# Column norms of the normalised inputs moved from the scalar engine to accumulated matmuls, with the row split between engines adjusted

A Trainium2 kernel in raw Bass, reviewed for correctness before it was run.

## The reference

~~~python
import numpy as np
import jax
import jax.numpy as jnp
def _softmax(x, axis=-1):
    return jax.nn.softmax(x, axis=axis)
def _gelu(x):
    return jax.nn.gelu(x, approximate=True)
def _silu(x):
    return jax.nn.silu(x)
def _sigmoid(x):
    return jax.nn.sigmoid(x)
def _layernorm(x, axis=-1, eps=1e-05):
    m = jnp.mean(x, axis=axis, keepdims=True)
    v = jnp.var(x, axis=axis, keepdims=True)
    return (x - m) / jnp.sqrt(v + eps)
def _scatter_add(tgt, idx, src, axis=0):
    return tgt.at[idx].add(src)
def _segment_sum(src, seg, n):
    return jax.ops.segment_sum(src, seg, n)
kernel_name = 'mk_gnn_ffn_d1_gnn_r8_de1b23'
def setup_inputs(seed: int=0):
    np.random.seed(seed)
    _w = jnp.asarray
    def _rec_inputs():
        import jax
        import jax.numpy as jnp
        _gk = jax.random.key(seed)
        x = -0.0003713 + 1 * jax.random.normal(jax.random.fold_in(_gk, 1), (6250, 256), jnp.float32)
        _s = jax.random.randint(jax.random.fold_in(_gk, 2), (50000,), 0, 6250, jnp.int32)
        _d = jax.random.randint(jax.random.fold_in(_gk, 3), (50000,), 0, 6250, jnp.int32)
        _loop = jnp.arange(6250, dtype=jnp.int32)
        src = jnp.concatenate([_s, _d, _loop])
        dst = jnp.concatenate([_d, _s, _loop])
        _o = jnp.argsort(dst, stable=True)
        src = src[_o]
        dst = dst[_o]
        edge_weight = jax.random.uniform(jax.random.fold_in(_gk, 12), (106250,), jnp.float32, 0.0, 0.999998)
        return (x, src, dst, edge_weight)
    x, src, dst, edge_weight = _rec_inputs()
    def _L0_gnn_setup():
        import jax, jax.numpy as jnp
        import numpy as np
        THR_A = 0.1
        THR_W = 0.1
        N, M, F_IN, F_OUT = (6250, 50000, 256, 256)
        key = jax.random.key(seed)
        k1, k2, k3, k4, k5, k6 = jax.random.split(key, 6)
        x = jax.random.normal(k1, (N, F_IN), dtype=jnp.float32)
        edge_index = jax.random.randint(k2, (2, M), 0, N, dtype=jnp.int64)
        edge_weight = jax.random.uniform(k3, (M,), dtype=jnp.float32)
        node_lock = jax.random.randint(k4, (1000,), 0, N, dtype=jnp.int64)
        W = jax.random.normal(k5, (F_OUT, F_IN), dtype=jnp.float32) / np.sqrt(F_IN)
        b = jax.random.normal(k6, (F_OUT,), dtype=jnp.float32) * 0.01
        return {'x': x, 'edge_index': edge_index, 'edge_weight': edge_weight, 'node_lock': node_lock, 'W': W, 'b': b}
    _L0_gnn_all = _L0_gnn_setup()
    _L0_gnn_in = {k: v for k, v in _L0_gnn_all.items() if k in ('node_lock', 'W', 'b')}
    del _L0_gnn_all
    def _L0_ffn_setup():
        import jax, jax.numpy as jnp
        import numpy as np
        E = 8
        K = 2
        D = 256
        H = 512
        DOUT = 256
        EPS = 1e-05
        key = jax.random.key(seed)
        ks = jax.random.split(key, 9)
        s = 0.02
        return {'x': jax.random.normal(ks[0], (4, 1024, D), jnp.float32), 'gamma': 1.0 + 0.05 * jax.random.normal(ks[1], (D,), jnp.float32), 'beta': 0.05 * jax.random.normal(ks[2], (D,), jnp.float32), 'Wr': 0.01 * jax.random.normal(ks[3], (D, E), jnp.float32), 'br': jnp.zeros((E,), jnp.float32), 'W1': s * jax.random.normal(ks[4], (E, D, H), jnp.float32), 'b1': s * jax.random.normal(ks[5], (E, H), jnp.float32), 'W2': s * jax.random.normal(ks[6], (E, H, DOUT), jnp.float32), 'b2': s * jax.random.normal(ks[7], (E, DOUT), jnp.float32)}
    _L0_ffn_all = _L0_ffn_setup()
    _L0_ffn_in = {k: v for k, v in _L0_ffn_all.items() if k in ('gamma', 'beta', 'Wr', 'br', 'W1', 'b1', 'W2', 'b2')}
    del _L0_ffn_all
    return {'x': x, 'src': src, 'dst': dst, 'edge_weight': edge_weight, 'L0_gnn_node_lock': _L0_gnn_in['node_lock'], 'L0_gnn_W': _L0_gnn_in['W'], 'L0_gnn_b': _L0_gnn_in['b'], 'L0_ffn_gamma': _L0_ffn_in['gamma'], 'L0_ffn_beta': _L0_ffn_in['beta'], 'L0_ffn_Wr': _L0_ffn_in['Wr'], 'L0_ffn_br': _L0_ffn_in['br'], 'L0_ffn_W1': _L0_ffn_in['W1'], 'L0_ffn_b1': _L0_ffn_in['b1'], 'L0_ffn_W2': _L0_ffn_in['W2'], 'L0_ffn_b2': _L0_ffn_in['b2']}
def reference(x, src, dst, edge_weight, L0_gnn_node_lock, L0_gnn_W, L0_gnn_b, L0_ffn_gamma, L0_ffn_beta, L0_ffn_Wr, L0_ffn_br, L0_ffn_W1, L0_ffn_b1, L0_ffn_W2, L0_ffn_b2):
    import jax
    import jax.numpy as jnp
    def _L0_gnn_ref(x, edge_index, edge_weight, node_lock, W, b):
        import jax, jax.numpy as jnp
        import numpy as np
        THR_A = 0.1
        THR_W = 0.1
        N, M, F_IN, F_OUT = (6250, 50000, 256, 256)
        n, f_in = x.shape
        norm_node_in = jnp.linalg.norm(x, axis=0)
        norm_all_in = jnp.linalg.norm(norm_node_in) / f_in
        thr_wi = THR_W * norm_all_in / norm_node_in
        W_pruned = jnp.where(jnp.abs(W) < thr_wi[None, :], 0.0, W)
        W_eff = jnp.where(norm_all_in > 1e-08, W_pruned, W)
        h = x @ W_eff.T
        src, dst = (edge_index[0], edge_index[1])
        locked = jnp.zeros((n,), dtype=bool).at[node_lock].set(True)
        lock = locked[dst] | (src == dst)
        msg = edge_weight[:, None] * h[src]
        norm_feat_msg = jnp.linalg.norm(msg, axis=1)
        norm_all_msg = jnp.sum(norm_feat_msg) / msg.shape[0]
        mask0 = (norm_feat_msg < THR_A * norm_all_msg) & ~lock
        msg = jnp.where(mask0[:, None], 0.0, msg)
        out = jax.ops.segment_sum(msg, dst, num_segments=n) + b
        return out
    def _L0_ffn_ref(x, gamma, beta, Wr, br, W1, b1, W2, b2):
        import jax, jax.numpy as jnp
        import numpy as np
        E = 8
        K = 2
        D = 256
        H = 512
        DOUT = 256
        EPS = 1e-05
        mu = jnp.mean(x, axis=-1, keepdims=True)
        var = jnp.mean(jnp.square(x - mu), axis=-1, keepdims=True)
        xn = (x - mu) * jax.lax.rsqrt(var + EPS) * gamma + beta
        logits = jnp.einsum('bsd,de->bse', xn, Wr) + br
        top_vals, top_idx = jax.lax.top_k(logits, K)
        w = jax.nn.softmax(top_vals, axis=-1)
        w_full = jnp.einsum('bsk,bske->bse', w, jax.nn.one_hot(top_idx, E, dtype=w.dtype))
        y = jnp.zeros(x.shape[:-1] + (DOUT,), x.dtype)
        for e in range(E):
            h = jax.nn.gelu(jnp.einsum('bsd,dh->bsh', xn, W1[e]) + b1[e], approximate=False)
            y_e = jnp.einsum('bsh,hd->bsd', h, W2[e]) + b2[e]
            y = y + y_e * w_full[..., e, None]
        return y
    edge_index = jnp.stack([src, dst])
    x = x + _L0_gnn_ref(_layernorm(x, axis=-1), edge_index, edge_weight, L0_gnn_node_lock, L0_gnn_W, L0_gnn_b)
    x = x + _L0_ffn_ref(_layernorm(x, axis=-1)[None], L0_ffn_gamma, L0_ffn_beta, L0_ffn_Wr, L0_ffn_br, L0_ffn_W1, L0_ffn_b1, L0_ffn_W2, L0_ffn_b2)[0]
    return x
_drawn_inputs = setup_inputs
def setup_inputs(seed=0):
    import zlib
    import numpy as np
    out = dict(_drawn_inputs(seed))
    spreads = {'L0_ffn_br': (0.0, 0.376)}
    factors = {'L0_gnn_b': 8.0,
     'L0_ffn_gamma': 8.0,
     'L0_ffn_beta': 8.0,
     'L0_ffn_Wr': 3.778,
     'L0_ffn_W1': 2.728,
     'L0_ffn_b1': 31.573,
     'L0_ffn_b2': 8.0}
    for name, (base, spread) in spreads.items():
        noise = np.random.default_rng([zlib.crc32(name.encode()), seed]).standard_normal(out[name].shape)
        drawn = base * np.exp(spread * noise) if base else spread * noise
        out[name] = jnp.asarray(drawn.astype(out[name].dtype))
    for name, factor in factors.items():
        out[name] = (out[name] * factor).astype(out[name].dtype)
    return out
~~~

## The kernel before

This version passed the check below.

Parts that the change does not touch are left out, as marked.

~~~python
from contextlib import ExitStack
import concourse.bass as bass
from concourse import mybir
ALU = mybir.AluOpType
ACT = mybir.ActivationFunctionType
AX = mybir.AxisListType
F32 = mybir.dt.float32
I32 = mybir.dt.int32
BF16 = mybir.dt.bfloat16
P = 128
GROUP = 7
PACK = 8
PACKS = 5
AHEAD = 3
BATCH = 16
EPS = 1e-5
BIG = 65536.0
class Chain:
    def __init__(self, engine, sem, base=0):
        self.engine, self.sem, self.base, self.n = engine, sem, base, 0
    def __call__(self, instruction):
        self.n += 1
        instruction.then_inc(self.sem, 1)
        self.engine.wait_ge(self.sem, self.base + self.n)
def gnn_moe_kernel(nc, x, src, dst, edge_weight, node_lock, W, b, gamma, beta, Wr, br, W1, b1, W2, b2, out):
    N, D = x.shape
    E, = src.shape
    NLOCK, = node_lock.shape
    EXPERTS, _, H = W1.shape
    KC = D // P
    HC = H // P
    WINDOWS = -(-N // P)
    GROUPS = WINDOWS // GROUP
    TAIL = N - (WINDOWS - 1) * P
    DUMMY = WINDOWS
    SLOTS_W = WINDOWS + 1
    NOWHERE = SLOTS_W * P - 1
    TILES = -(-E // P)
    ROWGROUPS = -(-TILES // P)
    BATCHES = -(-TILES // BATCH)
    TCOLS = BATCHES * BATCH
    STEPS = 880
    assert STEPS >= TILES + WINDOWS and STEPS % (PACKS * PACK) == 0
    ITERS = STEPS // (PACKS * PACK)
    ROUNDS = -(-(TILES * WINDOWS) // STEPS)
    TAB = STEPS + AHEAD * PACK
    FTILES = 2 * WINDOWS + EXPERTS
    REGION = (WINDOWS + 1) * P
    IDLE = EXPERTS * REGION
    SPARE = IDLE + EXPERTS * P
    SLOT_ROWS = SPARE + 2 * P
    LTILES = -(-NLOCK // P)
    HROW = D + 1
    assert BATCHES % 2 == 0 and BATCHES > 6 * GROUPS + 2 and LTILES <= 8 and WINDOWS % GROUP == 0 and TILES < ROWGROUPS * P and FTILES % 2 == 0
    h_dram = nc.dram_tensor("h_rows", (WINDOWS * P, HROW), F32).ap()
    lock_dram = nc.dram_tensor("lock_row", (WINDOWS, P), F32).ap()
    xs_dram = nc.dram_tensor("slot_inputs", (SLOT_ROWS, D), F32).ap()
    ys_dram = nc.dram_tensor("slot_outputs", (FTILES * P, D), F32).ap()
    with ExitStack() as ctx:
        def sb(name, shape, dt=F32):
            return ctx.enter_context(nc.sbuf_tensor(name, shape, dt))
        def sem(name):
            return ctx.enter_context(nc.semaphore(name))
# ... lines 64 to 77 left out
        ps = ctx.enter_context(nc.psum_tensor("ps", [P, 8, 512], F32))
# ... lines 79 to 91 left out
        with ExitStack() as c1:
            def sb1(name, shape, dt=F32):
                return c1.enter_context(nc.sbuf_tensor(name, shape, dt))
            def sem1(name):
                return c1.enter_context(nc.semaphore(name))
            RP = ROWGROUPS * P
# ... lines 98 to 103 left out
            WT = sb1("WT", [P, KC, D])
            srcI = lockrow[:, 3 * RP + KC * D:3 * RP + KC * D + TCOLS].bitcast(I32)
            absw = lockrow[:, 3 * RP + KC * D + TCOLS:3 * RP + KC * D + 2 * TCOLS]
            acol = sb1("acol", [P, TCOLS], BF16)
            bcol = sb1("bcol", [P, TCOLS], BF16)
            w_parts = sb1("w_parts", [P, 3, TCOLS], BF16)
            lockcol = sb1("lockcol", [P, 3, 8])
            lockcol_i = sb1("lockcol_i", [P, 8], I32)
            diag = lockrow[:, 0:2 * RP].rearrange("p (m g e) -> p m g e", m=2, g=ROWGROUPS)
            mnmx = sb1("mnmx", [P, 2, ROWGROUPS])
            cand = lockrow[:, 2 * RP:3 * RP]
            oneB = spare[:, 0:BATCH * P].bitcast(BF16).rearrange("p (s b t) -> p s b t", s=2, t=BATCH)
            oneA = sb1("oneA", [P, 2, WINDOWS, BATCH], BF16)
            partA = sb1("partA", [P, 2, 3, WINDOWS, BATCH], BF16)
            iota_t = spare[:, BATCH * P:BATCH * P * 3 // 2].bitcast(BF16).rearrange("p (b t) -> p b t", t=BATCH)
            lockhist = sb1("lockhist", [P, P])
            norms = sb1("norms", [P, WINDOWS])
            small = sb1("small", [P, 4])
            cleared = sem1("cleared")
            consts = sem1("consts")
# ... lines 124 to 134 left out
            with nc.Block() as block:
                @block.gpsimd
                def _(pool):
# ... lines 138 to 140 left out
                    nc.gpsimd.memset(lock_i[:, :], NOWHERE)
                    nc.gpsimd.memset(lockrow[:, DUMMY * P:], 0.0)
                    nc.gpsimd.memset(xnT[:, :, WINDOWS * P:], 0.0)
                    nc.gpsimd.memset(acc[:, WINDOWS - 1:SLOTS_W, :], 0.0).then_inc(cleared, 1)
                    nc.gpsimd.memset(ident[:, :], 0.0).then_inc(v1, 1)
                    nc.gpsimd.memset(ones[:, :], 1.0).then_inc(v1, 1)
                    nc.gpsimd.memset(eps_col[:, :], EPS)
                    nc.gpsimd.iota(iota_row[:, :], [[1, TAB]], base=0, channel_multiplier=0,
                                   allow_small_or_imprecise_dtypes=True)
                    nc.gpsimd.iota(pid[:, :], [[1, 1]], base=0, channel_multiplier=1,
                                   allow_small_or_imprecise_dtypes=True)
                    nc.gpsimd.iota(winlo[:, :], [[P, 2]], base=0, channel_multiplier=P,
                                   allow_small_or_imprecise_dtypes=True)
                    pool.wait_ge(v1, 2)
                    nc.gpsimd.affine_select(out=ident[:, :], in_=ident[:, :], compare_op=ALU.not_equal, fill=1.0,
                                            base=0, pattern=[[-1, P]], channel_multiplier=1)
                    nc.gpsimd.affine_select(out=before[:, :], in_=ones[:, :], compare_op=ALU.is_gt, fill=0.0,
# ... lines 158 to 185 left out
                def _(pe):
                    pe.wait_ge(consts, 1)
                    for a, ready in ((0, 2), (1, 1), (2, 0)):
# ... lines 189 to 192 left out
                        for g in range(ROWGROUPS):
                            last = pe.transpose(psf[:, a * 1024 + g * P:a * 1024 + (g + 1) * P],
                                                rows_f[:, a, g, :], ident[:, :])
                        last.then_inc(turned, 1)
                    pe.wait_ge(rows_float, 3)
                    pe.transpose(ps[:, 6, 0:8], lock_f[:, :], ident[0:8, 0:8]).then_inc(turned, 1)
                    pe.wait_ge(W_in, 16)
                    for k in range(KC):
                        for o in range(KC):
                            last = pe.transpose(ps[:, 7, k * D + o * P:k * D + (o + 1) * P],
                                                wrow[:, o, k * P:(k + 1) * P], ident[:, :])
                    last.then_inc(turned, 1)
                    pe.wait_ge(diag_ready, 1)
                    pe.wait_ge(rec_ready, 2)
                    for m in range(2):
                        for g in range(ROWGROUPS):
                            last = pe.matmul(psf[0:SLOTS_W, m * 1024 + g * P:m * 1024 + (g + 1) * P],
                                             ones[:, 0:SLOTS_W], diag[:, m, g, :], start=True, stop=True)
                    last.then_inc(ranges_up, 1)
                    pe.wait_ge(steps_ready, 1)
                    pe.matmul(ps[0:SLOTS_W, 4, 0:1], before[0:SLOTS_W, 0:SLOTS_W], ntab[0:SLOTS_W, 2:3],
                              start=True, stop=True)
                    pe.matmul(ps[:, 4, 2:3], ones[0:SLOTS_W, :], ntab[0:SLOTS_W, 2:3],
                              start=True, stop=True).then_inc(prefix_ready, 1)
                @block.vector
                def _(dve):
# ... lines 219 to 225 left out
                    dve.wait_ge(rows_float, 3)
                    chain(dve.tensor_reduce(mnmx[:, 0, :], rows_f[:, 1], AX.X, ALU.min))
                    chain(dve.tensor_reduce(mnmx[:, 1, :], rows_f[:, 1], AX.X, ALU.max))
                    dve.wait_ge(consts, 1)
                    for m in range(2):
                        for g in range(ROWGROUPS):
                            last = dve.tensor_scalar(diag[:, m, g, :], ident[:, :], mnmx[:, m, g:g + 1], None, ALU.mult)
                    last.then_inc(diag_ready, 1)
                    dve.wait_ge(turned, 1)
                    dve.tensor_copy(rec[:, :, 0], psf[:, 0:TCOLS]).then_inc(rec_ready, 1)
                    dve.wait_ge(turned, 2)
                    dve.tensor_copy(rec[:, :, 1], psf[:, 1024:1024 + TCOLS]).then_inc(rec_ready, 1)
                    dve.wait_ge(turned, 3)
                    dve.tensor_copy(rec[:, :, 2], psf[:, 2048:2048 + TCOLS]).then_inc(rec_ready, 1)
                    dve.wait_ge(turned, 4)
                    dve.tensor_copy(lockcol[:, 0, :], ps[:, 6, 0:8]).then_inc(rec_ready, 1)
# ... lines 242 to 260 left out
                    wn = slice(0, SLOTS_W)
                    chain(dve.tensor_scalar(cand[wn, 0:TILES], psf[wn, 1024:1024 + TILES], winlo[wn, 0:1], BIG,
                                            ALU.is_lt, ALU.mult))
                    chain(dve.tensor_tensor(cand[wn, 0:TILES], cand[wn, 0:TILES], iota_row[wn, 0:TILES], ALU.add))
                    chain(dve.tensor_reduce(ntab[wn, 0:1], cand[wn, 0:TILES], AX.X, ALU.min))
                    chain(dve.tensor_scalar(ntab[wn, 0:1], ntab[wn, 0:1], float(TILES), None, ALU.min))
                    chain(dve.scalar_tensor_tensor(cand[wn, 0:TILES], psf[wn, 0:TILES], winlo[wn, 1:2],
                                                   iota_row[wn, 1:TILES + 1], ALU.is_lt, ALU.mult))
                    chain(dve.tensor_reduce(ntab[wn, 1:2], cand[wn, 0:TILES], AX.X, ALU.max))
                    chain(dve.tensor_tensor(small[wn, 0:1], ntab[wn, 1:2], ntab[wn, 0:1], ALU.subtract))
                    chain(dve.tensor_scalar(small[wn, 1:2], pid[wn, :], float(WINDOWS), None, ALU.is_lt))
                    chain(dve.tensor_scalar(ntab[wn, 2:3], small[wn, 0:1], 0.0, small[wn, 1:2], ALU.max, ALU.mult))
                    dve.sem_inc(steps_ready, 1)
                    dve.wait_ge(prefix_ready, 1)
                    chain(dve.tensor_copy(ntab[wn, 3:4], ps[wn, 4, 0:1]))
                    chain(dve.tensor_tensor(ntab[wn, 4:5], ntab[wn, 3:4], ntab[wn, 2:3], ALU.add))
                    chain(dve.tensor_tensor(ntab[wn, 5:6], ntab[wn, 0:1], ntab[wn, 3:4], ALU.subtract))
                    chain(dve.tensor_scalar(ntab[wn, 6:7], pid[wn, :], float(-DUMMY), None, ALU.add))
                    chain(dve.tensor_copy(small[:, 2:3], ps[:, 4, 2:3]))
                    chain(dve.tensor_scalar(cand[:, 0:ROUNDS], iota_row[:, 0:ROUNDS], float(STEPS), small[:, 2:3],
                                            ALU.mult, ALU.is_lt))
                    chain(dve.tensor_reduce(small[:, 3:4], cand[:, 0:ROUNDS], AX.X, ALU.add))
                    chain(dve.tensor_scalar(rounds_i[:, 0:1], small[:, 3:4], 1.0, None, ALU.max))
            ACT_NORMS = 5
            xn_ready_dve = sem1("xn_ready_dve")
            xn = tail_region[:, 0:GROUP * D].rearrange("p (w d) -> p w d", w=GROUP)
            std = sb1("std", [P, GROUP])
            var_ready, std_ready = sem1("var_ready"), sem1("std_ready")
            sums_ready, norms_ready = sem1("sums_ready"), sem1("norms_ready")
            stats = sb1("stats", [P, GROUP, 6])
            mv = sb1("mv", [P, GROUP, 2])
            rstd = sb1("rstd", [P, 2, GROUP])
            junk = sb1("junk", [P, D])
            junk_rows = lockrow[:, 0:GROUP * P]
            colsq = sb1("colsq", [P, KC, GROUPS])
            col = sb1("col", [P, 8, KC])
            prune = tail_region[:, 0:2 * KC * D].rearrange("p (m c d) -> p m c d", m=2, c=KC)
            xT = sb1("xT", [P, 3, KC, P])
            def h_slot(j):
                return j % 2 if j < GROUP - 1 else 2
            hrow = tail_region[:, 0:2 * GROUP * HROW].rearrange("p (s w d) -> p s w d", s=2, w=GROUP)
            nsq = sb1("nsq", [P, 2, GROUP])
            xn_ready, xn_turned, xT_saved = sem1("xn_ready"), sem1("xn_turned"), sem1("xT_saved")
            colsum_ready = sem1("colsum_ready")
            v2, v3, v4 = sem1("v2"), sem1("v3"), sem1("v4")
            colsq_ready = sem1("colsq_ready")
            total_ready = sem1("total_ready")
            W_ready = sem1("W_ready")
            one_hots_ready, A_eq, hist_done = sem1("one_hots_ready"), sem1("A_eq"), sem1("hist_done")
            iota_ready, scale_ready = sem1("iota_ready"), sem1("scale_ready")
            lockB = sem1("lockB")
            lock_up, lock_out, lock_back = sem1("lock_up"), sem1("lock_out"), sem1("lock_back")
            xT_slot, h_up, h_down, h_norm, h_out = (sem1("xT_slot"), sem1("h_up"), sem1("h_down"), sem1("h_norm"),
                                                    sem1("h_out"))
            h_free = sem1("h_free")
            sum_up, thr_up = sem1("sum_up"), sem1("thr_up")
            zero_mm = sb1("zero_mm", [P, 3 * WINDOWS], BF16)
            zero_set = sem1("zero_set")
            with nc.Block() as block:
                @block.vector
                def _(dve):
                    chain = Chain(dve, v3)
                    chain(dve.memset(zero_mm[:, :], 0.0))
                    chain(dve.tensor_tensor(oneB[:, 0, :, 0:8], iota_row[:, 0:P].unsqueeze(2).to_broadcast([P, P, 8]),
                                            lockcol[:, 2, :].unsqueeze(1).to_broadcast([P, P, 8]), ALU.is_equal))
                    chain(dve.tensor_tensor(oneA[:, 0, :, 0:8],
                                            iota_row[:, 0:WINDOWS].unsqueeze(2).to_broadcast([P, WINDOWS, 8]),
                                            lockcol[:, 1, :].unsqueeze(1).to_broadcast([P, WINDOWS, 8]),
                                            ALU.is_equal))
                    dve.sem_inc(lockB, 1)
# ... lines 331 to 333 left out
                    def one_hots(at, s, n):
                        across = lambda ap, m: ap.unsqueeze(1).to_broadcast([P, m, BATCH])
                        dve.wait_ge(hist_done, n + 1)
                        dve.tensor_tensor(oneA[:, s], iota_t[:, 0:WINDOWS, :],
# ... lines 338 to 341 left out
                        dve.wait_ge(A_eq, n + 1)
                        dve.tensor_tensor(partA[:, s], oneA[:, s].unsqueeze(1).to_broadcast([P, 3, WINDOWS, BATCH]),
                                          w_parts[:, :, bass.ds(at, BATCH)].unsqueeze(2)
                                          .to_broadcast([P, 3, WINDOWS, BATCH]), ALU.mult).then_inc(one_hots_ready, 1)
                    dve.wait_ge(iota_ready, 1)
                    dve.wait_ge(x_in, 80)
                    with dve.Fori(0, GROUPS) as g:
                        c = Chain(dve, v2, g * 3)
                        for j in range(GROUP):
# ... lines 351 to 354 left out
                        for j in range(GROUP):
                            last = dve.bn_aggr(mv[:, j, :], stats[:, j, :])
                        c(last)
                        dve.sem_inc(var_ready, 1)
                        one_hots(g * (2 * BATCH), 0, g * 2)
                        dve.wait_ge(std_ready, g + 1)
                        c(dve.reciprocal(rstd[:, 0, :], std[:, :]))
                        dve.scalar_tensor_tensor(rstd[:, 1, :], mv[:, :, 0], -1.0, rstd[:, 0, :],
                                                 ALU.mult, ALU.mult).then_inc(scale_ready, 1)
                        dve.wait_ge(xn_turned, (g + 1) * GROUP)
                        for j in range(ACT_NORMS, GROUP):
                            dve.tensor_scalar(xn[:, j, :], acc[:, bass.ds(g * GROUP + j, 1), :]
                                              .rearrange("p a d -> p (a d)"), mv[:, j, 0:1], rstd[:, 0, j:j + 1],
                                              ALU.subtract, ALU.mult).then_inc(xn_ready_dve, 1)
                        one_hots(g * (2 * BATCH) + BATCH, 1, g * 2 + 1)
                    for n in range(2 * GROUPS, 2 * GROUPS + 2):
                        one_hots(n * BATCH, n % 2, n)
                    chain = Chain(dve, v4)
                    dve.wait_ge(colsq_ready, KC * GROUPS)
                    chain(dve.tensor_reduce(col[:, 0, :], colsq[:, :, :], AX.X, ALU.add))
                    dve.sem_inc(colsum_ready, 1)
                    dve.wait_ge(total_ready, 1)
                    chain(dve.tensor_reduce(col[:, 1, 0:1], ps[:, 7, 0:KC], AX.X, ALU.add))
                    dve.sem_inc(sums_ready, 1)
                    dve.wait_ge(norms_ready, 1)
                    chain(dve.reciprocal(col[:, 3, :], col[:, 2, :]))
                    chain(dve.tensor_scalar(col[:, 1, 0:1], col[:, 6, 1:2], 1.0 / D, None, ALU.mult))
                    chain(dve.tensor_scalar(col[:, 4, 0:1], col[:, 1, 0:1], 0.1, None, ALU.mult))
                    chain(dve.tensor_scalar(col[:, 5, :], col[:, 3, :], col[:, 4, 0:1], None, ALU.mult))
                    chain(dve.tensor_scalar(col[:, 6, 0:1], col[:, 1, 0:1], 1e-8, None, ALU.is_gt))
                    chain(dve.scalar_tensor_tensor(prune[:, 0], WT[:, :, :], -1.0, WT[:, :, :], ALU.mult, ALU.max))
                    for k in range(KC):
                        chain(dve.tensor_scalar(prune[:, 1, k, :], prune[:, 0, k, :], col[:, 5, k:k + 1],
                                                col[:, 6, 0:1], ALU.is_lt, ALU.mult))
                    chain(dve.tensor_tensor(prune[:, 0], prune[:, 1], WT[:, :, :], ALU.mult))
                    chain(dve.tensor_tensor(WT[:, :, :], WT[:, :, :], prune[:, 0], ALU.subtract))
                    dve.sem_inc(W_ready, 1)
                    with dve.Fori(0, (BATCHES - 2 * GROUPS) // 2 - 1) as i:
                        for s in range(2):
                            one_hots((i * 2 + (s + 2 * GROUPS + 2)) * BATCH, s, i * 2 + (s + 2 * GROUPS + 2))
                    chain2 = Chain(dve, rows_float, 3)
                    dve.wait_ge(h_down, GROUPS)
                    dve.wait_ge(hist_done, BATCHES + 3)
                    chain2(dve.tensor_tensor(junk[:, 0:3 * WINDOWS].rearrange("p (a w) -> p a w", a=3),
                                             ps[:, 5, 0:3 * WINDOWS].rearrange("p (a w) -> p a w", a=3),
                                             norms[:, :].unsqueeze(1).to_broadcast([P, 3, WINDOWS]), ALU.mult))
                    chain2(dve.tensor_reduce(col[:, 7, 0:1], junk[:, 0:3 * WINDOWS], AX.X, ALU.add))
                    dve.sem_inc(sum_up, 1)
                    dve.wait_ge(thr_up, 1)
                    chain2(dve.tensor_scalar(thr[:, :], ps[:, 7, 4:5], 1.0 / E, 0.1, ALU.mult, ALU.mult))
                @block.tensor
                def _(pe):
                    pe.sem_inc(xn_turned, GROUP)
                    pe.sem_inc(h_up, 1)
                    pe.sem_inc(hist_done, 2)
                    pe.wait_ge(lockB, 1)
                    for t in range(8):
                        last = pe.matmul(ps[0:WINDOWS, 6, 0:P], oneA[:, 0, :, t], oneB[:, 0, :, t],
                                         start=(t == 0), stop=(t == 7))
                    last.then_inc(lock_up, 1)
                    pe.matmul(ps[:, 5, 0:3 * WINDOWS], zero_mm[:, 0:P], zero_mm[:, :], start=True,
                              stop=False, skip_group_check=True)
                    def histogram(n, s):
                        pe.wait_ge(one_hots_ready, n + 1)
                        for t in range(BATCH):
                            last = pe.matmul(ps[:, 5, 0:3 * WINDOWS], oneB[:, s, :, t],
                                             partA[:, s, :, :, t].rearrange("p a w -> p (a w)"),
                                             start=False, stop=False, skip_group_check=True)
                        last.then_inc(hist_done, 1)
                    with pe.Fori(0, GROUPS) as g:
                        histogram(g * 2, 0)
                        for j in range(GROUP):
                            if j < ACT_NORMS:
                                pe.wait_ge(xn_ready, g * ACT_NORMS + j + 1)
                            else:
                                pe.wait_ge(xn_ready_dve, g * (GROUP - ACT_NORMS) + (j - ACT_NORMS) + 1)
                            if j == 0:
                                pe.wait_ge(xT_saved, g * KC + KC)
                            for k in range(KC):
                                last = pe.transpose(psf[:, k * 1024 + j * P:k * 1024 + (j + 1) * P],
                                                    xn[:, j, k * P:(k + 1) * P], ident[:, :])
                            last.then_inc(xn_turned, 1)
                        histogram(g * 2 + 1, 1)
                    for n in range(2 * GROUPS, 2 * GROUPS + 2):
                        histogram(n, n % 2)
                    pe.wait_ge(colsum_ready, 1)
                    pe.matmul(ps[:, 7, 0:KC], ones[:, :], col[:, 0, :], start=True, stop=True).then_inc(total_ready, 1)
                    pe.wait_ge(W_ready, 1)
                    with pe.Fori(0, GROUPS) as g:
                        for j in range(GROUP):
                            pe.wait_ge(xT_slot, g * GROUP + j + 1)
                            pe.wait_ge(h_norm, g * GROUP + j + 1)
                            for k in range(KC):
                                last = pe.matmul(ps[:, 2 + h_slot(j), 0:D], xT[:, h_slot(j), k, :], WT[:, k, :],
                                                 start=(k == 0), stop=(k == KC - 1))
                            last.then_inc(h_up, 1)
                            if j in (1, 3, 5, 6):
                                at = (1, 3, 5, 6).index(j)
                                histogram(g * 4 + (2 * GROUPS + 2 + at), at % 2)
                    with pe.Fori(0, (BATCHES - 6 * GROUPS) // 2 - 1) as i:
                        for s in range(2):
                            histogram(i * 2 + (6 * GROUPS + 2 + s), s)
                    pe.matmul(ps[:, 5, 0:3 * WINDOWS], zero_mm[:, 0:P], zero_mm[:, :], start=False,
                              stop=True, skip_group_check=True).then_inc(hist_done, 1)
                    pe.wait_ge(sum_up, 1)
                    pe.matmul(ps[:, 7, 4:5], ones[:, :], col[:, 7, 0:1], start=True, stop=True).then_inc(thr_up, 1)
                @block.scalar
                def _(act):
                    act.copy(iota_t[:, :, :], iota_row[:, 0:P].unsqueeze(2).to_broadcast([P, P, BATCH])
                             ).then_inc(iota_ready, 1)
                    act.sem_inc(xT_saved, KC)
                    act.sem_inc(h_norm, 2)
                    with act.Fori(0, GROUPS) as g:
                        act.wait_ge(var_ready, g + 1)
                        act.activation(std[:, :], mv[:, :, 1], ACT.Sqrt, bias=eps_col[:, :]).then_inc(std_ready, 1)
                        act.wait_ge(scale_ready, g + 1)
                        act.wait_ge(xn_turned, (g + 1) * GROUP)
                        for j in range(ACT_NORMS):
                            act.activation(xn[:, j, :], acc[:, bass.ds(g * GROUP + j, 1), :]
                                           .rearrange("p a d -> p (a d)"), ACT.Identity, scale=rstd[:, 0, j:j + 1],
                                           bias=rstd[:, 1, j:j + 1]).then_inc(xn_ready, 1)
                        act.wait_ge(xn_turned, (g + 2) * GROUP)
                        for k in range(KC):
                            act.copy(xnT[:, k, bass.ds(g * GROUP * P, GROUP * P)],
                                     psf[:, k * 1024:k * 1024 + GROUP * P])
                            act.activation(junk_rows[:, :], psf[:, k * 1024:k * 1024 + GROUP * P], ACT.Square,
                                           accum_out=colsq[:, k, bass.ds(g, 1)]).then_inc(xT_saved, 1)
                            act.wait_ge(xT_saved, g * KC + k + 1 + KC)
                    act.sem_inc(colsq_ready, KC * GROUPS)
                    act.wait_ge(sums_ready, 1)
                    act.activation(col[:, 2, :], col[:, 0, :], ACT.Sqrt)
                    act.activation(col[:, 6, 1:2], col[:, 1, 0:1], ACT.Sqrt).then_inc(norms_ready, 1)
                    act.copy(xT[:, 0], xnT[:, :, 0:P]).then_inc(xT_slot, 1)
                    def keep_h(g, s, use, last):
                        for j in range(GROUP):
                            act.copy(xT[:, h_slot((j + 1) % GROUP)], xnT[:, :, bass.ds((g * GROUP + j + 1) * P, P)]
                                     ).then_inc(xT_slot, 1)
                            act.wait_ge(h_up, g * GROUP + j + 2)
                            if j == 0:
                                act.wait_ge(h_free, g + 1)
                            act.copy(hrow[:, s, j, 0:D], ps[:, 2 + h_slot(j), 0:D])
                            act.wait_ge(h_norm, g * GROUP + j + 2)
                            act.activation(junk[:, 0:D], ps[:, 2 + h_slot(j), 0:D], ACT.Square,
                                           accum_out=nsq[:, s, j:j + 1]).then_inc(h_norm, 1)
                        act.wait_ge(h_norm, g * GROUP + GROUP + 2)
                        act.activation(norms[:, bass.ds(g * GROUP, GROUP)], nsq[:, s, :], ACT.Sqrt)
                        act.activation(hrow[:, s, :, D], nsq[:, s, :], ACT.Sqrt).then_inc(h_down, 1)
                    by_groups(act, keep_h, 2)
                @block.sync
                def _(sp):
# ... lines 505 to 507 left out
                    sp.wait_ge(W_ready, 1)
                    sp.dma_start(lockrow[:, 0:WINDOWS * P],
                                 lock_dram.rearrange("(a w) e -> a (w e)", a=1).to_broadcast([P, WINDOWS * P])
                                 ).then_inc(lock_back, 16)
                    sp.sem_inc(h_free, 2)
# ... lines 513 to 518 left out
                    by_groups(sp, store_h, 2)
                    sp.wait_ge(h_out, GROUPS * 16)
                    sp.wait_ge(lock_back, 16)
        RPAR = EXPERTS * HC + 2 * KC
# ... lines 523 to 526 left out
        with ExitStack() as c2:
            def sb2(name, shape, dt=F32):
                return c2.enter_context(nc.sbuf_tensor(name, shape, dt))
            def sem2(name):
                return c2.enter_context(nc.semaphore(name))
# ... lines 532 to 542 left out
            GSIZE = PACK * HROW
            places = [tail_region[:, q * GSIZE:(q + 1) * GSIZE] for q in range(2)]
            places += [w2_sb[:, q * GSIZE:(q + 1) * GSIZE] for q in range(PACKS - 2)]
            G = [place.rearrange("p (u d) -> p u d", u=PACK) for place in places]
# ... lines 547 to 550 left out
            S = w2_sb[:, at:at + 4 * P].rearrange("p (q n) -> p q n", q=4)
            zeros = w2_sb[:, at + 4 * P:at + 4 * P + D]
            TH = TAB // 2
# ... lines 554 to 568 left out
            with nc.Block() as block:
                @block.sync
                def _(sp):
# ... lines 572 to 577 left out
                    sp.dma_start(param_rows[chunks + KC:RPAR, :], beta.rearrange("(c k) -> c k", k=P)
                                 ).then_inc(params_in, 16)
                    sp.dma_start(br_b[:, :], br.rearrange("(a d) -> a d", a=1).to_broadcast([P, EXPERTS])
                                 ).then_inc(params_in, 16)
                    sp.dma_start(Wr_sb[:, :, :], Wr.rearrange("(c k) e -> k c e", k=P)).then_inc(params_in, 16)
                    sp.dma_start(bias_b[:, :], b.rearrange("(a d) -> a d", a=1).to_broadcast([P, D])
                                 ).then_inc(params_in, 16)
                    sp.wait_ge(zeros_set, 1)
# ... lines 586 to 618 left out
                def _(act):
# ... lines 620 to 632 left out
                    with act.Fori(0, rounds) as r:
                        act.wait_ge(tab_ready, r + 1)
                        with act.Fori(0, ITERS) as i:
                            for s in range(PACKS):
# ... lines 637 to 641 left out
                                for u in range(PACK):
                                    act.activation(keepw[s][:, u, :], lockrow[:, bass.ds(wins[u] * P, P)],
                                                   ACT.Identity, scale=coef[:, s, 5, u:u + 1],
                                                   bias=coef[:, s, 4, u:u + 1]).then_inc(keep_ready, 1)
                @block.tensor
                def _(pe):
                    pe.sem_inc(messages_up, PACKS * PACK)
                    rounds = pe.value_load(rounds_i[0:1, 0:1], min_val=1, max_val=ROUNDS)
                    def tables_up(r):
                        pe.wait_ge(steps_placed, r + 1)
                        for q in range(2):
# ... lines 653 to 656 left out
                            last = pe.matmul(ps[:, 2 + q, 0:TH], table_rows[0:SLOTS_W, 2, :], steps,
                                             start=True, stop=True)
                        last.then_inc(tab_up, 1)
                    with pe.Fori(0, rounds) as r:
                        tables_up(r)
                        with pe.Fori(0, ITERS) as i:
                            for s in range(PACKS):
                                for u in range(PACK):
# ... lines 665 to 667 left out
                                    pe.matmul(ps[:, 4 + u % 4, 0:D], S[:, u % 4, :], G[s][:, u, 0:D],
                                              start=True, stop=True).then_inc(messages_up, 1)
                @block.vector
                def _(dve):
# ... lines 672 to 747 left out
        XG = 3
        with ExitStack() as c3:
            def sb3(name, shape, dt=F32):
                return c3.enter_context(nc.sbuf_tensor(name, shape, dt))
            def sem3(name):
                return c3.enter_context(nc.semaphore(name))
# ... lines 754 to 802 left out
            with nc.Block() as block:
# ... lines 804 to 969 left out
                def _(pe):
                    pe.sem_inc(routed3, 1)
                    pe.transpose(ps[:, 7, 0:RPAR], param_rows[:, :], ident[0:RPAR, 0:RPAR]).then_inc(weights_turned, 1)
                    pe.wait_ge(param_kept, 1)
                    for k in range(KC):
# ... lines 975 to 1028 left out
        with ExitStack() as c4:
            def sb4(name, shape, dt=F32):
                return c4.enter_context(nc.sbuf_tensor(name, shape, dt))
            def sem4(name):
                return c4.enter_context(nc.semaphore(name))
            XS = 3
            UNROLL = 6
# ... lines 1036 to 1044 left out
            y_free = sem4("y_free")
            def tiles(engine, stages, of_experts=True, of_rows=False):
                behind_most = 2
                per_slot = UNROLL // XS
# ... lines 1049 to 1151 left out
        with ExitStack() as c5:
            def sb5(name, shape, dt=F32):
                return c5.enter_context(nc.sbuf_tensor(name, shape, dt))
            def sem5(name):
                return c5.enter_context(nc.semaphore(name))
# ... lines 1157 to 1161 left out
            with nc.Block() as block:
# ... lines 1163 to 1198 left out
                def _(sp):
                    with sp.Fori(0, GROUPS - 1) as g:
                        sp.wait_ge(added, (g + 1) * (2 * GROUP))
                        sp.dma_start(out[bass.ds(g * (GROUP * P), GROUP * P), :].rearrange("(w p) d -> p w d", p=P),
                                     acc[:, bass.ds(g * GROUP, GROUP), :]).then_inc(stored, 16)
                    sp.wait_ge(added, GROUPS * 2 * GROUP)
                    lo = (GROUPS - 1) * GROUP
                    sp.dma_start(out[lo * P:(WINDOWS - 1) * P, :].rearrange("(w p) d -> p w d", p=P),
                                 acc[:, lo:WINDOWS - 1, :]).then_inc(stored, 16)
                    sp.dma_start(out[(WINDOWS - 1) * P:N, :], acc[0:TAIL, WINDOWS - 1, :]).then_inc(stored, 16)
                    sp.wait_ge(stored, (GROUPS + 1) * 16)
_INS = ['x', 'src', 'dst', 'edge_weight', 'L0_gnn_node_lock', 'L0_gnn_W', 'L0_gnn_b', 'L0_ffn_gamma', 'L0_ffn_beta',
        'L0_ffn_Wr', 'L0_ffn_br', 'L0_ffn_W1', 'L0_ffn_b1', 'L0_ffn_W2', 'L0_ffn_b2']
def kernel(**inputs):
# ... lines 1213 to 1218 left out
    for name in _INS:
        a = _np.ascontiguousarray(inputs[name])
        arrays[f"in_{name}_dram"] = a
        args.append(nc.dram_tensor(f"in_{name}_dram", a.shape, _mybir.dt.from_np(a.dtype), kind="ExternalInput").ap())
    args.append(nc.dram_tensor("out_0_dram", inputs['x'].shape, _mybir.dt.float32, kind="ExternalOutput").ap())
# ... lines 1224 to 1227 left out
~~~

## The change

The graph layer's weight pruning needs the sum of squares of each feature column of the layer-normed input. The scalar engine used to get it with a second pass over each transposed group, a `Square` with an accumulator. The change multiplies each normalised tile by itself on the tensor engine, sums the two 128-column diagonal blocks in PSUM bank 4 over all 49 windows, and lets the vector engine mask with the identity and reduce once. The time freed on the scalar engine pays for a sixth window of normalisation per group (`ACT_NORMS = 6`).

~~~diff
--- before.py
+++ after.py
@@ -280,9 +280,9 @@
                     chain(dve.tensor_scalar(cand[:, 0:ROUNDS], iota_row[:, 0:ROUNDS], float(STEPS), small[:, 2:3],
                                             ALU.mult, ALU.is_lt))
                     chain(dve.tensor_reduce(small[:, 3:4], cand[:, 0:ROUNDS], AX.X, ALU.add))
                     chain(dve.tensor_scalar(rounds_i[:, 0:1], small[:, 3:4], 1.0, None, ALU.max))
-            ACT_NORMS = 5
+            ACT_NORMS = 6
             xn_ready_dve = sem1("xn_ready_dve")
             xn = tail_region[:, 0:GROUP * D].rearrange("p (w d) -> p w d", w=GROUP)
             std = sb1("std", [P, GROUP])
             var_ready, std_ready = sem1("var_ready"), sem1("std_ready")
@@ -290,10 +290,9 @@
             stats = sb1("stats", [P, GROUP, 6])
             mv = sb1("mv", [P, GROUP, 2])
             rstd = sb1("rstd", [P, 2, GROUP])
             junk = sb1("junk", [P, D])
-            junk_rows = lockrow[:, 0:GROUP * P]
-            colsq = sb1("colsq", [P, KC, GROUPS])
+            diagonal = lockrow[:, 0:D].rearrange("p (c n) -> p c n", c=KC)
             col = sb1("col", [P, 8, KC])
             prune = tail_region[:, 0:2 * KC * D].rearrange("p (m c d) -> p m c d", m=2, c=KC)
             xT = sb1("xT", [P, 3, KC, P])
             def h_slot(j):
@@ -302,9 +301,9 @@
             nsq = sb1("nsq", [P, 2, GROUP])
             xn_ready, xn_turned, xT_saved = sem1("xn_ready"), sem1("xn_turned"), sem1("xT_saved")
             colsum_ready = sem1("colsum_ready")
             v2, v3, v4 = sem1("v2"), sem1("v3"), sem1("v4")
-            colsq_ready = sem1("colsq_ready")
+            products_up = sem1("products_up")
             total_ready = sem1("total_ready")
             W_ready = sem1("W_ready")
             one_hots_ready, A_eq, hist_done = sem1("one_hots_ready"), sem1("A_eq"), sem1("hist_done")
             iota_ready, scale_ready = sem1("iota_ready"), sem1("scale_ready")
@@ -369,10 +368,12 @@
                         one_hots(g * (2 * BATCH) + BATCH, 1, g * 2 + 1)
                     for n in range(2 * GROUPS, 2 * GROUPS + 2):
                         one_hots(n * BATCH, n % 2, n)
                     chain = Chain(dve, v4)
-                    dve.wait_ge(colsq_ready, KC * GROUPS)
-                    chain(dve.tensor_reduce(col[:, 0, :], colsq[:, :, :], AX.X, ALU.add))
+                    dve.wait_ge(products_up, 1)
+                    chain(dve.tensor_tensor(diagonal, ps[:, 4, 0:D].rearrange("p (c n) -> p c n", c=KC),
+                                            ident[:, :].unsqueeze(1).to_broadcast([P, KC, P]), ALU.mult))
+                    chain(dve.tensor_reduce(col[:, 0, :], diagonal, AX.X, ALU.add))
                     dve.sem_inc(colsum_ready, 1)
                     dve.wait_ge(total_ready, 1)
                     chain(dve.tensor_reduce(col[:, 1, 0:1], ps[:, 7, 0:KC], AX.X, ALU.add))
                     dve.sem_inc(sums_ready, 1)
@@ -413,8 +414,11 @@
                                          start=(t == 0), stop=(t == 7))
                     last.then_inc(lock_up, 1)
                     pe.matmul(ps[:, 5, 0:3 * WINDOWS], zero_mm[:, 0:P], zero_mm[:, :], start=True,
                               stop=False, skip_group_check=True)
+                    for k in range(KC):
+                        pe.matmul(ps[:, 4, k * P:(k + 1) * P], zero_mm[:, 0:P], zero_mm[:, 0:P], start=(k == 0),
+                                  stop=False, skip_group_check=True)
                     def histogram(n, s):
                         pe.wait_ge(one_hots_ready, n + 1)
                         for t in range(BATCH):
                             last = pe.matmul(ps[:, 5, 0:3 * WINDOWS], oneB[:, s, :, t],
@@ -432,10 +436,18 @@
                                 pe.wait_ge(xT_saved, g * KC + KC)
                             for k in range(KC):
                                 last = pe.transpose(psf[:, k * 1024 + j * P:k * 1024 + (j + 1) * P],
                                                     xn[:, j, k * P:(k + 1) * P], ident[:, :])
+                            for k in range(KC):
+                                last = pe.matmul(ps[:, 4, k * P:(k + 1) * P], xn[:, j, k * P:(k + 1) * P],
+                                                 xn[:, j, k * P:(k + 1) * P], start=False, stop=False,
+                                                 skip_group_check=True)
                             last.then_inc(xn_turned, 1)
                         histogram(g * 2 + 1, 1)
+                    for k in range(KC):
+                        last = pe.matmul(ps[:, 4, k * P:(k + 1) * P], zero_mm[:, 0:P], zero_mm[:, 0:P], start=False,
+                                         stop=True, skip_group_check=True)
+                    last.then_inc(products_up, 1)
                     for n in range(2 * GROUPS, 2 * GROUPS + 2):
                         histogram(n, n % 2)
                     pe.wait_ge(colsum_ready, 1)
                     pe.matmul(ps[:, 7, 0:KC], ones[:, :], col[:, 0, :], start=True, stop=True).then_inc(total_ready, 1)
@@ -475,13 +487,9 @@
                                            bias=rstd[:, 1, j:j + 1]).then_inc(xn_ready, 1)
                         act.wait_ge(xn_turned, (g + 2) * GROUP)
                         for k in range(KC):
                             act.copy(xnT[:, k, bass.ds(g * GROUP * P, GROUP * P)],
-                                     psf[:, k * 1024:k * 1024 + GROUP * P])
-                            act.activation(junk_rows[:, :], psf[:, k * 1024:k * 1024 + GROUP * P], ACT.Square,
-                                           accum_out=colsq[:, k, bass.ds(g, 1)]).then_inc(xT_saved, 1)
-                            act.wait_ge(xT_saved, g * KC + k + 1 + KC)
-                    act.sem_inc(colsq_ready, KC * GROUPS)
+                                     psf[:, k * 1024:k * 1024 + GROUP * P]).then_inc(xT_saved, 1)
                     act.wait_ge(sums_ready, 1)
                     act.activation(col[:, 2, :], col[:, 0, :], ACT.Sqrt)
                     act.activation(col[:, 6, 1:2], col[:, 1, 0:1], ACT.Sqrt).then_inc(norms_ready, 1)
                     act.copy(xT[:, 0], xnT[:, :, 0:P]).then_inc(xT_slot, 1)
~~~

## The check

The check is the build for the chip, then a run in the instruction-level simulator with its race detector on. The run must end, and the outputs must be finite and agree with the reference within bounds. The ways it can end:

A. it passes
B. a data race: two accesses to the same memory (SBUF, PSUM or DRAM) that nothing orders, a PSUM bank conflict among them
C. a semaphore race: a wait that different increments can meet, or an increment or clear that is not ordered with a wait and can change what the wait sees
D. deadlock or hang: instructions wait on each other for ever, whether the build finds the cycle, the simulator stops, or the run times out
E. NaN or inf turns up in an output or on the way
F. wrong values: finite, but they differ from the reference by more than the check allows
G. a read of memory that was never written or still holds another tile's data, or an access out of bounds
H. the build refuses the kernel: no space, an operand or instruction that the hardware rules do not allow, or a check of the builder such as low-precision accumulation
I. the chip stops the program with an error

## The review, before the run

Sizes: WINDOWS = 49, GROUP = 7, GROUPS = 7, KC = 2, D = 256.

**PSUM bank 4, bits and data.** Both products share the bank, so a second start flag would matter.
- The opening zero matmuls use `start=(k == 0)`. The first clears the bank's written bits and writes columns 0:128. The second finds clear bits at 128:256 and overwrites.
- That second write matters, because the earlier edge-weight transposes (`a = 2`, starting at column 2048 of `psf`) left data there. The Trainium skill's PSUM page makes the cleared region the whole 2 KiB bank, so nothing stale is added.
- All later products use `start=False`. `zero_mm` has 147 columns, so `0:P` fits, and its memset precedes `lockB`.

**Bank 4, other users.**
- Transposes fill `psf` at `k * 1024 + j * P`, which is banks 0 to 3. Histograms use 5, the lock table 6 and totals 7.
- `h_slot(6) = 2` puts h into bank 4, but only after `pe.wait_ge(W_ready, 1)`. The vector engine's read of bank 4 is chained before that.
- The vector engine reads after `products_up`, carried by the last closing matmul. PE then writes bank 5 only, so there is no bank conflict.

**xn reuse.** `last` is now the second product matmul, so `xn_turned` covers the transposes and the products. The scalar and vector engines both wait `(g + 1) * GROUP` before rewriting, with GROUP pre-incremented. `prune` overlays xn in `tail_region` and is written after `products_up`, hence after the last PE read.

**Counts for the new split.** `xn_ready` rises 6 per group and PE waits `g * 6 + j + 1` for j = 0..5. `xn_ready_dve` rises 1 per group and PE waits `g + 1`. Both sides derive from ACT_NORMS, and `rstd` holds all seven columns.

**xT_saved.** It starts at 2 and each group adds 2, now on the copies. PE's wait `g * KC + KC` therefore needs every earlier group's copies complete before the banks are overwritten.

**Removed scalar self-wait (least trusted place).** `act.wait_ge(xT_saved, ...)` also ordered the scalar engine's xnT writes before its own later reads.
- Groups 0 to 5 are still ordered through PE: `xT_saved`, then `xn_turned`, then the scalar wait.
- Nobody waits on `xT_saved` for group 6. Its windows 42 to 48 are first read at g = 5, j = 6 of `keep_h`. By then the scalar engine has waited `h_up`, which follows PE's `xT_slot` wait, and those slot copies follow the group 6 copies on the scalar queue.
- This relies on a later scalar increment implying that earlier scalar work is complete. The passing version already relied on that: its `act.copy(xnT...)` carried no increment, and `norms` is covered only by the next instruction's `h_down`.
- The same chain protects banks 2 and 3 from the first h matmuls.

**lockrow scratch.** `diagonal` takes columns 0:256, inside the old `junk_rows` area. The broadcast DMA into lockrow waits for `W_ready`, after the reduce. Both new vector operations go through `chain`, so the read after write is fenced.

**Deadlock.** PE closes the products before histograms 14 and 15. The vector engine's `one_hots` 14 and 15 need `hist_done` 15 and 16, which are the two initial increments plus histograms up to 13. All are already issued, so there is no cycle.

**Values.** Partition m, column n of block k holds the sum over rows of feature `k*128+m` times `k*128+n`. The diagonal gives `col[p, 0, k]` in the same layout as before. Padding rows of the last window are zero, so xn is zero there. Accumulation is fp32, and a threshold change of about 1e-6 flips practically no weights.

**Legality.** There is one PSUM input for the vector operation and fp32 for both product operands. The broadcast, reduce and `skip_group_check` forms already occur in the kernel. The bf16 zero matmuls write only zeros.

Chances: A 87%, B 5%, C 1%, D 1%, E 1%, F 2%, G 1%, H 2%, I 0%.
Forecast: A.

## The result

The version passed the check.

## Why

The new version passed the check, and so did the version before it. No run with a part left out is shown, so which line is essential is read from the code.

**Two sums in one bank.** Bank 4 holds both 128-column blocks of the products. The opening zero matmuls use `start=(k == 0)`, so the bank's bits are cleared once. The Trainium skill's page on PSUM says that such a clear takes the whole 2 KiB bank in the written quadrants. The second zero matmul therefore overwrites columns 128:256, and every product follows with `start=False`. A `start=True` on block 1 once block 0 held a sum would have cleared block 0's bits, and its next product would have replaced the sum (not run).

**Old contents of bank 4.** The first block left transposes (`a = 2`) and the prefix results (`ps[0:SLOTS_W, 4, 0:1]` and `ps[:, 4, 2:3]`) there. The opening pair covers all 256 columns that are read later. The products cover them too, and the first product into a block would overwrite where the bits are clear. Full cover matters because the identity mask multiplies and does not select: a NaN off the diagonal would survive the multiplication by zero.

**The reader of bank 4.** The vector engine waits with `dve.wait_ge(products_up, 1)`, and the increment sits on the last closing matmul. The tensor engine's next work, up to its wait on `colsum_ready`, is histograms in bank 5. The matmul for `h` reaches bank 4 through `h_slot(6) = 2` only after `W_ready`, which the vector engine raises after its chained read.

**Reuse of `xn`.** `last` is bound anew in the second loop, so `last.then_inc(xn_turned, 1)` fires with the final product. Writers of the next group wait for `(g + 1) * GROUP`, with 7 given at the start. Had the increment stayed on the transposes, the next group could have overwritten a tile that a product was still reading (not run).

**The split.** `xn_ready` rises by 6 a group and is awaited at `g * 6 + j + 1` for j = 0 to 5. `xn_ready_dve` rises by 1 and is awaited at `g + 1`.

**The removed self-wait.** `xT_saved` starts at 2 and gains 2 a group, now from the copies themselves. For trips 1 to 6 the tensor engine waits for `g * KC + KC`, which counts the copies of every earlier trip. It then raises `xn_turned`, on which the scalar engine waits.

The copies of trip 6 bring the count to 16, and nothing waits for that number. They are covered by later scalar increments: `norms_ready` leads to `W_ready` and so to the first `h` matmul, and `xT_slot` leads to `h_up` and back. The unchanged code leans on the same rule. `act.activation(col[:, 2, :], col[:, 0, :], ACT.Sqrt)` has no increment, and its result is covered only by `norms_ready` on the next instruction.

**Scratch and padding.** `diagonal` lies in columns 0:256 of the former `junk_rows`, and the DMA into `lockrow` waits for `W_ready`. The last window has 106 real rows; the 22 others are zero and add nothing.

**Not settled.** The size of the rounding change in the column sums was not printed, nor the margin to the bounds. Nothing shows whether the change made the kernel faster.

## On a chip

The pass does not show on silicon that a later scalar increment covers trip 6's copies, which carry no awaited count of their own; the skill's page on PSUM calls the scalar queue strict FIFO, but no chip run is shown. The clearing of a whole bank by the first matmul is stated there as measured on trn2, so that part rests on firmer ground. The rounding of the fp32 products on the chip rests on nothing shown.

## The review in hindsight

The forecast was right. The deciding step was following the removed `act.wait_ge(xT_saved, ...)` to the one trip without a replacement, finding the first later read of those windows at g = 5, j = 6, and naming the path through `xT_slot` and `h_up`. The review also saw that the passing version already let a later scalar increment stand for earlier work.

Three small flaws remain. As earlier users of bank 4 it named only the edge-weight transposes, and left out the prefix matmuls, which come later in that block and are printed: `pe.matmul(ps[0:SLOTS_W, 4, 0:1], ...)` and the one into `ps[:, 4, 2:3]`. They do no harm, since the first opening zero matmul clears the bank's bits and the pair overwrites the columns, but a list of users should hold them. The figure "about 1e-6" for the shift of the threshold was given without a derivation, and no run shown measures it. The review also said that the second zero write matters for the old data; with the bits clear, the first product into block 1 would have overwritten that data anyway.

## What to carry to other kernels

When a reduction moves from an engine's accumulator into PSUM and is opened by a start flag, check that the first matmul, and no later one while the sum is still being added to, clears the bank's bits in every quadrant that the sum uses, that every column read later is written, and that the semaphore which freed the source tile now fires after the new reader. When a self-wait goes away, list each access it ordered and find another path for each, the last loop trip above all, since no later trip waits for it. If a mask is applied by multiplying, the masked-out entries must be finite too.
